# A change to a kernel

A Trainium2 kernel in Tile for eight cores. Each change is traced through the code before it is run; then its result is given, and at the end why.

## The inputs

From the reference program:

~~~python
kernel_name = 'mk_recurrent_d1_jaxref_r4_c27aff'
~~~

The reference program's inputs, by name, type and shape, before any split over the cores:

~~~text
L0_attn_hidden_states: bfloat16 [2, 2048, 1024]
L0_attn_w_qkv: bfloat16 [1536, 1024]
L0_attn_b_qkv: bfloat16 [1536]
L0_attn_w_dense: bfloat16 [1024, 1024]
L0_attn_b_dense: bfloat16 [1024]
L0_ffn_W: bfloat16 [1024, 1024]
L0_ffn_b: bfloat16 [1024]
L0_ffn_A: bfloat16 [1024, 32]
L0_ffn_Bmat: bfloat16 [32, 1024]
L0_ffn_LiMEs: bfloat16 [8, 32]
~~~

## The kernel

This version passes the check below.

~~~python
import numpy as np
import ml_dtypes
import concourse.tile as tile
import concourse.bass as bass
from concourse import mybir
A = mybir.AluOpType
F = mybir.ActivationFunctionType
BF = mybir.dt.bfloat16
F32 = mybir.dt.float32
PSUM = bass.MemoryType.PSUM
X = mybir.AxisListType.X
GROUPS = [list(range(8))]
S = 2048
CH = 256
def input_shard_spec():
    return {
        "L0_attn_w_qkv": (("core_b", "hbm"), None),
        "L0_attn_b_qkv": (("core_b", "hbm"),),
    }
def _consts():
    d = np.arange(0, 32, 2, dtype=np.float32) / 32
    inv = 1.0 / (np.float32(1000000.0) ** d)
    fr = np.outer(np.arange(S, dtype=np.float32), inv)
    emb = np.concatenate([fr, fr], -1).T
    cos = np.tile(np.cos(emb), (4, 1))
    sin = np.tile(np.sin(emb), (4, 1))
    eye = np.eye(128, dtype=np.float32)
    rot32 = np.zeros((32, 32), np.float32)
    for m in range(32):
        if m < 16:
            rot32[m + 16, m] = -1.0
        else:
            rot32[m - 16, m] = 1.0
    rot = np.kron(np.eye(4, dtype=np.float32), rot32)
    reps = []
    for g in range(2):
        r = np.zeros((128, 128), np.float32)
        p = np.zeros((128, 128), np.float32)
        r[32 * g : 32 * g + 32] = np.tile(np.eye(32, dtype=np.float32), (1, 4))
        p[32 * g : 32 * g + 32] = np.tile(rot32, (1, 4))
        reps += [r, p]
    mats = np.concatenate([eye, rot] + reps, 1)
    bf = ml_dtypes.bfloat16
    return mats.astype(bf), np.stack([cos, sin], 1).astype(bf)
def _segments(c):
    q0 = 2 * c
    whole = [(j, 0, 256, 0, False) for j in range(max(0, q0 - 6), q0)]
    segs = [(q0, 0, 128, 0, True), (q0, 128, 128, 0, False), (q0 + 1, 128, 128, 0, True)]
    if c < 4:
        return segs + whole
    j = q0 - 7
    segs.append((j, 0, 128, 0, False))
    segs += whole
    segs.append((j, 128, 128 if c in (5, 7) else 64, 64, False))
    segs.append((j - 1, 0, 64, 64, False))
    if c >= 6:
        segs.append((3, 0, 256, 64, False))
    return segs
def _slots(c):
    slots, cur, used = [], [], 0
    for kt, q, n, p0, tri in _segments(c):
        while n:
            take = min(n, 512 - used)
            cur.append((kt, q, take, p0, tri, used))
            used += take
            q += take
            n -= take
            if used == 512:
                slots.append((cur, used))
                cur, used = [], 0
    if cur:
        slots.append((cur, used))
    return slots
NORM2_SAFE = 1.5625
BIAS_SAFE = 0.5
PAIR_FROM = 5
MIN_FILL = 1.2
PE_SLOW = 1.24
class _Clock:
    def __init__(self):
        self.pe = self.act = self.dve = self.dma = 0.0
    def mm(self, cost, ready=0.0):
        self.pe = max(self.pe, ready) + cost * PE_SLOW
        return self.pe
    def on(self, eng, cost, ready):
        t = max(getattr(self, eng), ready + 0.1) + cost
        setattr(self, eng, t)
        return t
    def load(self, kb, transpose=False):
        self.dma += kb / 284.0 + 0.12 if transpose else kb / 322.0
        return self.dma + 1.0
class _Fill:
    def __init__(self, ck):
        self.q = []
        self.ck = ck
        self.late = []
        self.cur = None
        self.forced = False
        self.warm = None
        self.hook = lambda: None
    def add(self, gen, ready=0.0, key=0):
        e = [gen, ready, key]
        self.q.append(e)
        self.q.sort(key=lambda v: v[2])
        return e
    def step(self, e):
        try:
            e[1] = next(e[0]) or 0.0
        except StopIteration:
            self.q.remove(e)
    def pull(self, until):
        while self.ck.pe + 0.25 <= until:
            e = next((e for e in self.q if e[2] == 0 and e[1] <= self.ck.pe), None)
            if e is not None:
                self.step(e)
                continue
            e = self.cur
            if e not in self.q or e[1] > self.ck.pe:
                e = self.cur = next((e for e in self.q if e[1] <= self.ck.pe), None)
            if e is None:
                t = min((e[1] for e in self.q), default=1e9)
                if t + 0.25 > until:
                    return
                self.ck.pe = t
                continue
            self.step(e)
            self.hook()
    def drain(self, e):
        self.forced = True
        while e in self.q:
            if self.warm and e[1] > self.ck.pe + 0.4:
                self.warm(int((e[1] - self.ck.pe - 0.3) / 0.08))
            self.ck.pe = max(self.ck.pe, e[1])
            self.step(e)
            self.hook()
        self.forced = False
    def run_late(self, now):
        due = [v for v in self.late if v[0] <= now]
        self.late = [v for v in self.late if v[0] > now]
        for _, f in due:
            f()
def kernel(tc, ins, outs):
    nc = tc.nc
    x = ins["L0_attn_hidden_states"]
    wqkv, bqkv = ins["L0_attn_w_qkv"], ins["L0_attn_b_qkv"]
    wd, bd = ins["L0_attn_w_dense"], ins["L0_attn_b_dense"]
    W, b, Am, Bm, Li = (ins["L0_ffn_" + k] for k in ("W", "b", "A", "Bmat", "LiMEs"))
    out = outs[0]
    mats_np, cs_np = _consts()
    mats_d = nc.inline_tensor(mats_np, name="mats_c")
    cs_d = nc.inline_tensor(cs_np, name="cossin_c")
    pid = nc.sync.partition_id()
    bq_i = pid // 4
    ET = mybir.EngineType
    from contextlib import ExitStack
    with ExitStack() as st:
        P1 = st.enter_context(tc.tile_pool(name="p1", bufs=1))
        P2 = st.enter_context(tc.tile_pool(name="p2", bufs=2))
        P3 = st.enter_context(tc.tile_pool(name="p3", bufs=3))
        P4 = st.enter_context(tc.tile_pool(name="p4", bufs=4))
        PP = st.enter_context(tc.tile_pool(name="pp", bufs=3))
        PS = st.enter_context(tc.tile_pool(name="psnd", bufs=5))
        ps_s = st.enter_context(tc.tile_pool(name="ps_s", bufs=5, space=PSUM))
        ps_c = st.enter_context(tc.tile_pool(name="ps_c", bufs=1, space=PSUM))
        ps_m = st.enter_context(tc.tile_pool(name="ps_m", bufs=2, space=PSUM))
        st.enter_context(tc.manual_schedule(engines={ET.PE, ET.Activation, ET.SP, ET.DVE, ET.Pool}))
        mats = P1.tile([128, 768], BF, name="mats")
        eye, rot = mats[:, 0:128], mats[:, 128:256]
        neg = P1.tile([128, 33], BF, name="neg")
        rep = [(mats[:, 256 + 256 * g : 384 + 256 * g], mats[:, 384 + 256 * g : 512 + 256 * g]) for g in range(2)]
        wqT = P1.tile([128, 8, 384], BF, name="wqT")
        wkv = P1.tile([128, 8, 4, 32], BF, name="wkv")
        wrow = P1.tile([128, 384], BF, name="wrow")
        QT = [P1.tile([128, S], BF, name=f"QT{g}") for g in range(2)]
        KT = [P1.tile([128, S], BF, name=f"KT{g}") for g in range(2)]
        V = P1.tile([128, 16, 64], BF, name="V")
        xoT = P1.tile([128, 8, 512], BF, name="xoT")
        WT = P1.tile([128, 8, 1024], BF, name="WT")
        wdT = P1.tile([128, 8, 1024], BF, name="wdT")
        AW = P1.tile([128, 8, 40], BF, name="AW")
        LiT = P1.tile([32, 8], BF, name="LiT")
        LiS = P1.tile([8, 32], BF, name="LiS")
        Baug = P1.tile([128, 1024], BF, name="Baug")
        pick = P1.tile([128, 32], BF, name="pick")
        Vz = P1.tile([128, 8, 64], BF, name="Vz")
        onesz = P1.tile([128, 32], BF, name="onesz")
        rowsb = [P1.tile([128, 512], BF, name=f"rows{i}") for i in range(2)]
        b8 = P1.tile([1, 8], BF, name="b8")
        zpT = P1.tile([128, 512], BF, name="zpT")
        zT = P1.tile([32, 512], BF, name="zT")
        u_t = P1.tile([128, 8, 512], BF, name="u_t")
        xres = P1.tile([128, 8, 512], BF, name="xres")
        xo = [u_t[:, 2 * i : 2 * i + 2, :].rearrange("p a f -> p (a f)") for i in range(4)]
        ones = P1.tile([128, 128], BF, name="ones")
        tril = P1.tile([128, 128], BF, name="tril")
        mhalf = P1.tile([128, 4], F32, name="mhalf")
        rall = P1.tile([128, 16, 8], F32, name="rall")
        mxs = P1.tile([128, 8, 3], F32, name="mxs")
        mx = P1.tile([128, 3], F32, name="mx")
        bqr = P1.tile([1, 384], BF, name="bqr", tag="T")
        gr = P1.tile([128, 4], F32, name="gr")
        bnd = P1.tile([1, 1], F32, name="bnd")
        unsafe = P1.tile([1, 1], mybir.dt.int32, name="unsafe")
        UNITS = [(0, 256), (256, 256), (512, 512), (1024, 512), (1536, 512)]
        nu = len(UNITS)
        stb = [P1.tile([128, n // 128, 128], BF, name=f"stb{i}") for i, (r, n) in enumerate(UNITS)]
        cst = {}
        xt = {}
        ck = _Clock()
        ck.dma = 0.8
        at = {}
        fill = _Fill(ck)
        dq = []
        def dve_work(lead=1.0):
            while dq and ck.dve < ck.pe + lead and dq[0][0] <= max(ck.dve, ck.pe) + 0.1:
                dq.pop(0)[1]()
        fill.hook = dve_work
        def load_x(u):
            r0, n = UNITS[u]
            xt[u] = []
            for r in range(r0, r0 + n, 256):
                t_ = P4.tile([128, 2, 1024], BF, name="xt", tag="xt")
                nc.sync.dma_start(t_[:], x[bass.ds(bq_i, 1), r : r + 256, :].rearrange("o (n p) d -> p (o n) d", p=128))
                xt[u] += [t_[:, 0, :], t_[:, 1, :]]
                at["x", u, (r - r0) // 256] = ck.load(512)
        xTs = {}
        def load_xT(u):
            r0, n = UNITS[u]
            xTs[u] = P3.tile([128, 8, 512], BF, name="xT", tag="xT")[:, :, 0:n]
            nc.sync.dma_start_transpose(xTs[u], x[bass.ds(bq_i, 1), r0 : r0 + n, :].rearrange("o t d -> (o t) d"))
            at["xT", u] = ck.load(2 * n, True)
        def load_cs(u, eng):
            r0, n = UNITS[u]
            cst[u] = P2.tile([128, 2, 512], BF, name="cst", tag="cst")[:, :, 0:n]
            eng.dma_start(cst[u], cs_d[:, :, r0 : r0 + n])
            at["cs", u] = ck.load(n / 2)
        load_x(0)
        nc.sync.dma_start_transpose(wqT[:], wqkv[:, :])
        at["wq"] = ck.load(768, True)
        load_xT(0)
        nc.sync.dma_start(mats[:], mats_d[:, :])
        at["mats"] = ck.load(200)
        load_cs(0, nc.sync)
        bq2 = bqkv[:].rearrange("(o g c) -> o g c", o=1, g=2)
        nc.gpsimd.memset(ones[:], 1.0)
        nc.gpsimd.memset(mhalf[:], -0.5)
        nc.gpsimd.memset(neg[:], 0.0)
        nc.gpsimd.memset(neg[:, 0:2], -1.0)
        nc.gpsimd.memset(neg[:, 32:33], -1.0)
        nc.gpsimd.memset(wrow[:], 0.0)
        nc.scalar.dma_start(wrow[2:3, 0:256].rearrange("p (g c) -> p g c", g=2), bq2[:, :, 0:128])
        nc.scalar.dma_start(wrow[2:3, 256:384].rearrange("p (a g c) -> p a g c", a=2, g=2)[:, 0], bq2[:, :, 128:160])
        nc.scalar.dma_start(wrow[2:3, 256:384].rearrange("p (a g c) -> p a g c", a=2, g=2)[:, 1], bq2[:, :, 160:192])
        load_x(1)
        load_xT(1)
        nc.sync.dma_start(bqr[:], bqkv[:].unsqueeze(0))
        load_cs(1, nc.sync)
        load_x(2)
        load_xT(2)
        load_cs(2, nc.sync)
        load_x(3)
        load_xT(3)
        load_cs(3, nc.sync)
        for s_ in stb:
            nc.gpsimd.memset(s_[:], 0.0)
        nc.gpsimd.affine_select(tril[:], ones[:], [[1, 128]], A.is_ge, 0.0, base=0, channel_multiplier=-1)
        for r_ in rowsb:
            nc.gpsimd.memset(r_[:], 0.0)
        nc.gpsimd.memset(zpT[:], 0.0)
        nc.gpsimd.memset(zpT[32:33, :], 1.0)
        nc.gpsimd.memset(Baug[:], 0.0)
        nc.gpsimd.memset(pick[:], 0.0)
        nc.gpsimd.memset(pick[64:65, :], 1.0)
        nc.gpsimd.memset(Vz[0:64, :, :], 0.0)
        nc.gpsimd.memset(onesz[0:64, :], 0.0)
        nc.gpsimd.memset(onesz[64:128, :], 1.0)
        whi = P2.tile([128, 512], BF, name="whi", tag="raw")[0:33, 0:384]
        nc.gpsimd.memset(gr[:], 0.0)
        def proj_sums():
            wv4 = wqT[:].rearrange("p k (g c) -> p k g c", g=2)
            nc.gpsimd.tensor_copy(wkv[:, :, 0:2, :], wv4[:, :, :, 128:160])
            nc.gpsimd.tensor_copy(wkv[:, :, 2:4, :], wv4[:, :, :, 160:192])
            pws = ps_m.tile([128, 512], F32, name="pws", tag="m")
            for k in range(8):
                nc.tensor.matmul(pws[0:33, 0:256], lhsT=neg[:], rhs=wv4[:, k, :, 0:128], start=(k == 0), stop=False, skip_group_check=True)
            for k in range(8):
                nc.tensor.matmul(pws[0:33, 256:384], lhsT=neg[:], rhs=wkv[:, k, :, :].rearrange("p a c -> p (a c)"), start=False, stop=(k == 7), skip_group_check=True)
            ck.mm(1.5, at["wq"])
            nc.scalar.copy(whi[32:33, :], pws[32:33, 0:384])
            nc.scalar.copy(wrow[0:2, :], pws[0:2, 0:384])
            nc.vector.tensor_tensor(wrow[32:33, :], pws[32:33, 0:384], whi[32:33, :], op=A.subtract)
        def score_bound():
            pg = ps_m.tile([128, 4, 32], F32, name="pgram", tag="m")
            for k in range(8):
                for a in range(3):
                    for h in range(4):
                        w = wqT[:, k, 192 * a + 32 * h : 192 * a + 32 * h + 32] if a < 2 else wkv[:, k, h, :]
                        nc.tensor.matmul(pg[32 * h : 32 * h + 32, a, :], lhsT=w, rhs=w, start=(k == 0 and a == 0), stop=(k == 7 and a == 2),
                                         tile_position=(0, 32 * h), skip_group_check=True)
                ck.mm(0.06)
                if k < 7:
                    yield
            nc.vector.tensor_reduce(gr[:, 0:3], pg[:, 0:3, :], axis=X, op=A.add, apply_absolute_value=True)
            nc.vector.tensor_reduce(gr[0:1, 3:4], bqr[:], axis=X, op=A.max, apply_absolute_value=True)
            nc.vector.tensor_scalar(gr[0:1, 3:4], gr[0:1, 3:4], NORM2_SAFE / BIAS_SAFE, None, op0=A.mult)
            nc.vector.tensor_reduce(mx[:, 2:3], gr[:], axis=X, op=A.max)
            ck.on("dve", 0.5, ck.pe)
        def warm(n, pool=ps_c, tag="cd"):
            pw_ = pool.tile([128, 512], F32, name="warm", tag=tag)
            for _ in range(n):
                nc.tensor.matmul(pw_[:, 0:128], lhsT=ones[:], rhs=ones[:], start=True, stop=True)
        rstd = [P1.tile([128, n // 128], F32, name=f"rs{i}") for i, (r, n) in enumerate(UNITS)]
        rsb = [P1.tile([128, n // 128], BF, name=f"rsb{i}") for i, (r, n) in enumerate(UNITS)]
        def ln_stats(src, mv):
            stt = P3.tile([128, 2, 6], F32, name="stt", tag="stt")
            for k in range(2):
                nc.vector.bn_stats(stt[:, k, :], src[:, 512 * k : 512 * k + 512])
            nc.vector.bn_aggr(mv, stt[:])
        def stats(u):
            nt = UNITS[u][1] // 128
            E = nc.vector if u < 2 else nc.gpsimd
            mv = P3.tile([128, 4, 2], F32, name="mv", tag="mv")
            ve = P3.tile([128, 4], F32, name="ve", tag="ve")
            stt = {}
            def act_tile(i):
                nb = P3.tile([128, 1], F32, name="nb", tag="nb")
                jk = P2.tile([128, 1024], BF, name="jk", tag="xn")
                nc.scalar.activation(jk[:], xt[u][i], F.Copy, scale=-1.0 / 32768, accum_out=nb[:])
                nc.scalar.activation(jk[:], xt[u][i], F.Square, scale=1.0 / 32, bias=nb[:], accum_out=mv[:, i, 1:2])
                E.tensor_scalar(mv[:, i, 0:1], nb[:], -32.0, None, op0=A.mult)
                at["sa", u] = ck.on("act", 1.9, at["x", u, i // 2])
            def half(i, k):
                if k == 0 and 0 < u < 4 and max(ck.act, at["x", u, i // 2]) + 2.2 < max(ck.dve, at["x", u, i // 2]) + 1.3:
                    stt[i] = None
                    act_tile(i)
                elif k == 0:
                    stt[i] = P3.tile([128, 2, 6], F32, name="stt", tag="stt")
                if stt[i] is not None:
                    nc.vector.bn_stats(stt[i][:, k, :], xt[u][i][:, 512 * k : 512 * k + 512])
                    ck.on("dve", 0.61, at["x", u, i // 2])
                    if k == 1:
                        nc.vector.bn_aggr(mv[:, i, :], stt[i][:])
                        ck.dve += 0.2
                if i < nt - 1 or k == 0:
                    return
                s_, v = stb[u], ve[:, 0:nt]
                E.tensor_scalar(v, mv[:, 0:nt, 1], 1e-5, None, op0=A.add)
                nc.gpsimd.tensor_tensor(rstd[u][:], v, mhalf[:, 0:nt], op=A.pow)
                E.tensor_copy(s_[:, :, 0], mv[:, 0:nt, 0])
                E.tensor_copy(s_[:, :, 32], mv[:, 0:nt, 0])
                E.tensor_tensor(s_[:, :, 1], mv[:, 0:nt, 0], s_[:, :, 0], op=A.subtract)
                E.tensor_copy(rsb[u][:], rstd[u][:])
                E.tensor_tensor(s_[:, :, 2], v, rstd[u][:], op=A.mult)
                at["st", u] = max(ck.dve, at.get(("sa", u), 0.0)) + (1.5 if u < 2 else 2.3)
            for i in range(nt):
                for k in range(2):
                    dq.append((at["x", u, i // 2], lambda i=i, k=k: half(i, k)))
        def prep(u):
            r0, n = UNITS[u]
            nt = n // 128
            tok = slice(r0, r0 + n)
            first = u < 2
            fsm = n / 2400.0
            pst, ptag = (ps_s, "sc") if u == 0 else (ps_m, "m")
            def evac(o, i, ready, rate=1.0):
                ca, cd_ = 0.05 + n / 1200, 0.07 + rate * n / 960
                if max(ck.act, ready) + ca <= max(ck.dve, ready) + cd_:
                    nc.scalar.copy(o, i)
                    return ck.on("act", ca, ready)
                nc.vector.tensor_copy(o, i)
                return ck.on("dve", cd_, ready)
            def scaled(dst, src, ready):
                m = src.shape[0]
                if ck.act + 0.05 + n / 1200 < max(ck.dve, ready) + n / 1600:
                    raw = P2.tile([128, 512], BF, name="raw", tag="raw")[0:m, 0:n]
                    nc.scalar.copy(raw, src)
                    ready, src = ck.on("act", 0.05 + n / 1200, ready), raw
                    c1 = 0.07 + n / 1920
                else:
                    c1 = tt
                nc.vector.tensor_tensor(dst[:, 1, 0:n], src, sin[0:m, :], op=A.mult)
                nc.vector.tensor_tensor(dst[:, 0, 0:n], src, cos[0:m, :], op=A.mult)
                return ck.on("dve", 2 * c1, max(ready, tcr))
            tt = 0.07 + n / 960
            def have_stats():
                while ("st", u) not in at:
                    if fill.forced:
                        dq.pop(0)[1]()
                    else:
                        yield max(ck.pe + 0.5, at["x", u, nt // 2 - 1])
                yield max(at["st", u], at["mats"])
            late = u < 2
            cos = sin = rows = tcr = None
            def per_token():
                nonlocal cos, sin, rows, tcr
                pt = pst.tile([128, 2, 512], BF, name="pt", tag=ptag)
                for i in range(nt):
                    nc.tensor.transpose(pt[:, 0, 128 * i : 128 * i + 128], stb[u][:, i, :], eye)
                    nc.tensor.transpose(pt[:, 1, 128 * i : 128 * i + 128], rsb[u][:, i : i + 1].to_broadcast([128, 128]), eye)
                t = ck.mm(0.1 * nt)
                rows = rowsb[u % 2]
                rB = P2.tile([128, 512], BF, name="rB", tag="rB")
                crs = P2.tile([128, 2, 512], BF, name="crs", tag="crs")
                t = evac(rB[:, 0:n], pt[:, 1, 0:n], t, 0.5)
                evac(rows[0:33, 0:n], pt[0:33, 0, 0:n], t, 0.5)
                E = nc.vector if first else nc.gpsimd
                for a in range(2):
                    E.tensor_tensor(crs[:, a, 0:n], cst[u][:, a, :], rB[:, 0:n], op=A.mult)
                tcr = ck.on("dve", 0.14 + n / 960, t) if first else t + 2.4
                cos, sin = crs[:, 0, 0:n], crs[:, 1, 0:n]
            if not late:
                yield from have_stats()
                per_token()
            def gap():
                if u == 0 and dq and dq[0][0] < ck.dve + 0.3:
                    dq.pop(0)[1]()
            yield at["xT", u]
            pk = pst.tile([128, 512], F32, name="pk", tag=ptag)[:, 0:n]
            for k in range(8):
                nc.tensor.matmul(pk, lhsT=wkv[:, k, :, :].rearrange("p a c -> p (a c)"), rhs=xTs[u][:, k, :], start=(k == 0), stop=False)
                ck.mm(fsm)
                yield
            if late:
                yield from have_stats()
                per_token()
                gap()
            nc.tensor.matmul(pk, lhsT=wrow[:, 256:384], rhs=rows[:, 0:n], start=False, stop=True)
            t = ck.mm(fsm)
            tk = P2.tile([128, 2, 512], BF, name="tk", tag="tk")
            vT = P2.tile([128, 512], BF, name="vT", tag="vT")
            tvr = evac(vT[:, 0:n], pk, t)
            tkr = scaled(tk, pk, t)
            gap()
            yield
            pqs = {}
            def q_proj(g):
                pq = pst.tile([128, 512], F32, name="pq", tag=ptag)[:, 0:n]
                for k in range(8):
                    nc.tensor.matmul(pq, lhsT=wqT[:, k, 192 * g : 192 * g + 128], rhs=xTs[u][:, k, :], start=(k == 0), stop=False)
                    ck.mm(fsm)
                    yield
                nc.tensor.matmul(pq, lhsT=wrow[:, 128 * g : 128 * g + 128], rhs=rows[:, 0:n], start=False, stop=True)
                t = ck.mm(fsm)
                tq = P2.tile([128, 2, 512], BF, name="tq", tag="tq")
                pqs[g] = tq, scaled(tq, pq, t)
                if g == 0:
                    gap()
                yield
            kfree = {}
            def k_rep(g):
                pr = pst.tile([128, 512], F32, name="pr", tag=ptag)[:, 0:n]
                nc.tensor.matmul(pr, lhsT=rep[g][0], rhs=tk[:, 0, 0:n], start=True, stop=False)
                nc.tensor.matmul(pr, lhsT=rep[g][1], rhs=tk[:, 1, 0:n], start=False, stop=True)
                t = ck.mm(2 * fsm)
                at["k", u, g] = evac(KT[g][:, tok], pr, t)
            def q_rot(g):
                p2 = pst.tile([128, 512], F32, name="p2", tag=ptag)[:, 0:n]
                nc.tensor.matmul(p2, lhsT=rot, rhs=pqs[g][0][:, 1, 0:n], start=True, stop=True)
                t = ck.mm(fsm)
                nc.vector.tensor_tensor(QT[g][:, tok], p2, pqs[g][0][:, 0, 0:n], op=A.add)
                at["q", u, g] = ck.on("dve", tt, t)
            def v_tr():
                pv = pst.tile([128, 4, 128], BF, name="pv", tag=ptag)
                for i in range(nt):
                    nc.tensor.transpose(pv[:, i, :], vT[:, 128 * i : 128 * i + 128], eye)
                t = ck.mm(0.05 * nt)
                nc.vector.tensor_tensor(V[:, r0 // 128 : r0 // 128 + nt, :], pv[:, 0:nt, 64:128], rstd[u][:].unsqueeze(2).to_broadcast([128, nt, 64]), op=A.mult)
                ck.on("dve", 0.3, t)
                if r0 < 1024:
                    kt = slice(r0 // 128, r0 // 128 + nt)
                    nc.gpsimd.tensor_copy(Vz[64:128, kt, :], V[64:128, kt, :])
            yield from q_proj(0)
            yield from q_proj(1)
            yield max(tkr, pqs[0][1] - 0.8)
            k_rep(0)
            yield
            k_rep(1)
            yield pqs[0][1]
            q_rot(0)
            yield max(tvr, pqs[1][1] - 0.3)
            v_tr()
            yield pqs[1][1]
            q_rot(1)
        own = {}
        def own_stats(i):
            mv = P4.tile([128, 2], F32, name="mvo", tag="mvo")
            rs = P4.tile([128, 1], F32, name="rso", tag="rso")
            ln_stats(xo[i], mv[:])
            nc.gpsimd.tensor_scalar(rs[:], mv[:, 1:2], 1e-5, None, op0=A.add)
            nc.gpsimd.tensor_tensor(rs[:], rs[:], mhalf[:, 0:1], op=A.pow)
            own[i] = mv, rs
            ck.on("dve", 1.29, at["xo"])
        def own_apply(i):
            mv, rs = own[i]
            xn = P2.tile([128, 1024], BF, name="xn", tag="xn")
            nc.vector.tensor_scalar(xn[:], xo[i], mv[:, 0:1], rs[:], op0=A.subtract, op1=A.mult)
            nc.sync.dma_start_transpose(xoT[:, :, 128 * i : 128 * i + 128], xn[:])
            ck.on("dve", 0.46, at["xo"])
            ck.load(256, True)
        def load_own():
            for bb in range(2):
                for h in range(2):
                    src = x[bb, 1024 * h : 1024 * h + 1024, :].rearrange("(c s t) d -> s c t d", s=8, t=32)[bass.ds(pid, 1)]
                    nc.sync.dma_start(xo[2 * bb + h], src.rearrange("s c t d -> (s c) t d"))
                    at["xo"] = ck.load(256)
        def load_res():
            for bb in range(2):
                for o in range(2):
                    j = 32 * (2 * bb + o)
                    src = x[bb, :, 512 * o : 512 * o + 512].rearrange("(c s t) d -> s t c d", s=8, t=32)[bass.ds(pid, 1)]
                    nc.sync.dma_start(xres[j : j + 32, :, :], src.rearrange("s t c d -> (s t) c d"))
        def load_small():
            nc.sync.dma_start(AW[:, :, 0:32], Am[:, :].rearrange("(k p) r -> p k r", p=128))
            nc.sync.dma_start(LiS[:], Li[:, :])
            nc.sync.dma_start(Baug[0:32, :], Bm[:, :])
            nc.sync.dma_start(Baug[32:33, :], b[:].unsqueeze(0))
            nc.sync.dma_start(Baug[64:65, :], bd[:].unsqueeze(0))
            nc.sync.dma_start(b8[:], b[0:8].unsqueeze(0))
        def router():
            yield max(at["wd"], at["W"], at["small"]) + 2.0
            for i, t_ in enumerate((xTs[4][:, 0, 510:512], wdT[:, 7, 1022:1024], xTs[3][:, 0, 510:512])):
                nc.gpsimd.tensor_copy(mxs[:, i, 0:2], t_)
            nc.gpsimd.tensor_copy(AW[:, :, 32:40], WT[:, :, 0:8])
            eyef = P1.tile([128, 128], F32, name="eyef")
            nc.gpsimd.tensor_copy(eyef[:], eye)
            onef = P1.tile([2, 128], F32, name="onef")
            nc.gpsimd.memset(onef[:], 1.0)
            pl = ps_m.tile([32, 8], BF, name="pl", tag="m")
            nc.tensor.transpose(pl[:], LiS[:], eye[0:8, 0:8])
            nc.vector.tensor_copy(LiT[:], pl[:])
            pz = ps_m.tile([32, 512], F32, name="pz", tag="m")
            for k in range(8):
                nc.tensor.matmul(pz[:], lhsT=AW[:, k, 0:32], rhs=xoT[:, k, :], start=(k == 0), stop=(k == 7))
                ck.mm(0.22)
                yield
            nc.vector.tensor_copy(zT[:], pz[:])
            xa = xoT[:].rearrange("p k (a two) -> p k a two", two=2)
            za = zT[:].rearrange("p (a two) -> p a two", two=2)
            hs = P1.tile([128, 2, 2, 8], F32, name="hs")
            yield ck.on("dve", 0.8, ck.pe) + 0.8
            fill.drain(bound[0])
            for u in range(2):
                ph = ps_m.tile([128, 16], F32, name="ph", tag="m")
                for k in range(8):
                    nc.tensor.matmul(ph[:, 0:8], lhsT=xa[:, k, 128 * u : 128 * u + 128, 1], rhs=AW[:, k, 32:40], start=(k == 0), stop=False)
                nc.tensor.matmul(ph[:, 0:8], lhsT=ones[0:1, :], rhs=b8[:], start=False, stop=True)
                nc.tensor.matmul(ph[:, 8:16], lhsT=za[:, 128 * u : 128 * u + 128, 1], rhs=LiT[:], start=True, stop=True)
                nc.vector.tensor_copy(hs[:, u, :, :].rearrange("p a e -> p (a e)"), ph[:])
                ck.mm(0.4)
                yield
            for a in range(2):
                nc.vector.tensor_reduce(mx[:, a : a + 1], hs[:, :, a, :], axis=mybir.AxisListType.XY, op=A.max, apply_absolute_value=True)
            with tc.collective(replica_groups=GROUPS, shared_outs=[mxs[:]], sems=1) as cc:
                (recv,) = cc.sems
                n = cc.remote_dma_broadcast_einops(mxs[:], mx[:], remote_sem=recv, repeat="R p f -> S p R f")
                cc.wait_inc(recv, n, acquire=[mxs[:]])
            yield max(ck.pe, ck.dve) + 4.5
            mg = P1.tile([128, 3], F32, name="mg")
            nc.vector.tensor_reduce(mg[:], mxs[:].rearrange("p r a -> p a r"), axis=X, op=A.max)
            pm = ps_m.tile([3, 128], F32, name="pm", tag="m")
            nc.tensor.transpose(pm[:], mg[:], eyef[:])
            m2 = P1.tile([3, 1], F32, name="m2")
            nc.vector.tensor_reduce(m2[:], pm[:], axis=X, op=A.max)
            nc.vector.tensor_scalar(m2[:], m2[:], 1e-6, None, op0=A.max)
            nc.gpsimd.dma_start(bnd[:], m2[2:3, :])
            nc.gpsimd.tensor_scalar(unsafe[:], bnd[:], NORM2_SAFE, None, op0=A.is_gt)
            r2 = P1.tile([2, 1], F32, name="r2")
            nc.vector.reciprocal(r2[:], m2[0:2, :])
            dg = P1.tile([2, 2], F32, name="dg")
            nc.vector.tensor_scalar(dg[:], eyef[0:2, 0:2], r2[:], 0.5, op0=A.mult, op1=A.mult)
            yield ck.on("dve", 0.8, ck.pe) + 0.8
            pb = ps_m.tile([128, 2], F32, name="pb", tag="m")
            nc.tensor.matmul(pb[:], lhsT=onef[:], rhs=dg[:], start=True, stop=True)
            sc2 = P1.tile([128, 2], F32, name="sc2")
            nc.vector.tensor_copy(sc2[:], pb[:])
            lg = P1.tile([128, 2, 8], F32, name="lg")
            nc.vector.tensor_scalar(lg[:], hs[:, :, 0, :], sc2[:, 0:1], None, op0=A.mult)
            nc.vector.scalar_tensor_tensor(lg[:], hs[:, :, 1, :], sc2[:, 1:2], lg[:], op0=A.mult, op1=A.add)
            m8 = P1.tile([128, 2, 8], F32, name="m8")
            sm = P1.tile([128, 2, 1], F32, name="sm")
            nc.vector.tensor_reduce(sm[:], lg[:], axis=X, op=A.max)
            nc.vector.tensor_tensor(lg[:], lg[:], sm[:].to_broadcast([128, 2, 8]), op=A.subtract)
            yield ck.on("dve", 0.8, ck.pe) + 0.8
            nc.scalar.activation(lg[:], lg[:], F.Exp)
            nc.vector.tensor_reduce(sm[:], lg[:], axis=X, op=A.add)
            nc.vector.reciprocal(sm[:], sm[:])
            nc.vector.tensor_tensor(lg[:], lg[:], sm[:].to_broadcast([128, 2, 8]), op=A.mult)
            for u in range(2):
                nc.vector.max(m8[:, u, :], lg[:, u, :])
            mk = P1.tile([128, 2, 8], F32, name="mk")
            nc.vector.tensor_tensor(mk[:], lg[:], m8[:, :, 1:2].to_broadcast([128, 2, 8]), op=A.subtract)
            yield ck.on("dve", 0.8, ck.pe) + 0.8
            nc.scalar.activation(mk[:], mk[:], F.Exp, scale=-2.0)
            nc.vector.tensor_scalar(mk[:], mk[:], 1.0, None, op0=A.add)
            nc.vector.reciprocal(mk[:], mk[:])
            nc.vector.tensor_tensor(mk[:], mk[:], lg[:], op=A.mult)
            nc.vector.tensor_reduce(sm[:], mk[:], axis=X, op=A.add)
            nc.vector.tensor_scalar(sm[:], sm[:], 1e-9, None, op0=A.add)
            nc.vector.reciprocal(sm[:], sm[:])
            wb = P1.tile([128, 2, 8], BF, name="wb")
            nc.vector.tensor_tensor(wb[:], mk[:], sm[:].to_broadcast([128, 2, 8]), op=A.mult)
            yield ck.on("dve", 0.8, ck.pe) + 0.8
            pw = ps_m.tile([8, 2, 128], BF, name="pw", tag="m")
            for u in range(2):
                nc.tensor.transpose(pw[:, u, :], wb[:, u, :], eye)
            wT = P1.tile([8, 256], BF, name="wT")
            nc.vector.tensor_scalar(wT[:], pw[:].rearrange("p u a -> p (u a)"), 0.5, None, op0=A.mult)
            yield ck.on("dve", 0.8, ck.pe) + 0.8
            pp = ps_m.tile([32, 256], F32, name="pp", tag="m")
            nc.tensor.matmul(pp[:], lhsT=LiS[:], rhs=wT[:], start=True, stop=True)
            nc.vector.tensor_tensor(zpT[0:32, :].rearrange("p (a two) -> p a two", two=2), za,
                                    pp[:].unsqueeze(2).to_broadcast([32, 256, 2]), op=A.mult)
            ck.on("dve", 0.6, ck.pe)
            routed.append(True)
            for c in range(8):
                if c in half:
                    gates[c] = fill.add(gate(c), ck.pe + 1.0, 100 + 10 * c)
                elif c not in started:
                    gates[c] = early[c]
                    early[c][2] = 100 + 10 * c
            fill.q.sort(key=lambda v: v[2])
        TILES4 = [(bb, o, 32 * (2 * bb + o), slice(512 * o, 512 * o + 512)) for bb in range(2) for o in range(2)]
        def gate(c):
            pg = ps_m.tile([128, 512], F32, name="pg", tag="m")
            ahead = not routed
            started.add(c)
            if c not in half:
                for k in range(8):
                    for bb, o, j, oc in TILES4:
                        tk_ = slice(256 * bb + 32 * c, 256 * bb + 32 * c + 32)
                        nc.tensor.matmul(pg[j : j + 32, :], lhsT=xoT[:, k, tk_], rhs=WT[:, k, oc], start=(k == 0), stop=(ahead and k == 7), tile_position=(0, j), skip_group_check=True)
                    ck.mm(0.22)
                    if k < 7:
                        yield
            if ahead:
                nc.vector.tensor_copy(u_t[:, c, :], pg[:])
                ck.on("dve", 0.6, ck.pe)
                half.add(c)
                if routed:
                    gates[c] = fill.add(gate(c), ck.dve, 100 + 10 * c)
                return
            for bb, o, j, oc in TILES4:
                tk_ = slice(256 * bb + 32 * c, 256 * bb + 32 * c + 32)
                nc.tensor.matmul(pg[j : j + 32, :], lhsT=zpT[:, tk_], rhs=Baug[:, oc], start=(c in half), stop=True, tile_position=(0, j), skip_group_check=True)
            ck.mm(0.22)
            t = ck.pe
            if c in half:
                nc.vector.tensor_tensor(pg[:], pg[:], u_t[:, c, :], op=A.add)
                t = ck.on("dve", 0.6, t)
            def act():
                th = P2.tile([128, 512], F32, name="th", tag="th")
                nc.scalar.activation(th[:], pg[:], F.Tanh, scale=0.5)
                e = ck.on("act", 0.48, t)
                def mul():
                    nc.vector.scalar_tensor_tensor(u_t[:, c, :], th[:], 1.0, pg[:], op0=A.add, op1=A.mult)
                    ck.on("dve", 0.6, e)
                fill.late.append((e, mul))
            fill.late.append((t, act))
        half, started, routed, early = set(), set(), [], {}
        def gates_ahead():
            for c in range(8):
                early[c] = fill.add(gate(c), max(at["W"], ck.dma) + 3.0, 119 + 0.1 * c)
        sends, recvs, gates, done = {}, {}, {}, set()
        def exchange(c, g=None):
            snd = sends[c] if g is None else sends[c, g]
            w = 64 if g is None else 32
            rcv = P4.tile([128, 8, w], BF, name="rcv", tag="rcv")
            with tc.collective(replica_groups=GROUPS, shared_outs=[rcv[:]], sems=1) as cc:
                (recv,) = cc.sems
                n = cc.remote_dma_broadcast_einops(rcv[:], snd[:].rearrange("p s w -> p (s w)"), remote_sem=recv, rearrange="R p (S c) -> S p R c")
                cc.wait_inc(recv, n, acquire=[rcv[:]])
            if g is None:
                recvs[c, 0], recvs[c, 1] = rcv[:, :, 0:32], rcv[:, :, 32:64]
            else:
                recvs[c, g] = rcv[:]
        def dense(pd, c, k, cols=slice(0, 512)):
            for bb, o, j, oc in TILES4:
                w = slice(oc.start + cols.start, oc.start + cols.stop)
                lhsT, rhs = (pick[:], Baug[:, w]) if k is None else (recvs[c, k % 2][:, 4 * bb + k // 2, :], wdT[:, k, w])
                nc.tensor.matmul(pd[j : j + 32, 0 : cols.stop - cols.start], lhsT=lhsT, rhs=rhs, start=(k is None), stop=(k == 7), tile_position=(0, j), skip_group_check=True)
            ck.mm(0.22 * (cols.stop - cols.start) / 512)
        def gated(c):
            while c not in gates:
                yield ck.pe + 2.0
            fill.drain(gates[c])
            while fill.late:
                fill.run_late(1e9)
        def store(c, og, cs_, eng):
            for bb, o, j, oc in TILES4:
                dst = out[bb, CH * c : CH * c + CH, 512 * o + cs_.start : 512 * o + cs_.stop].rearrange("(r t) d -> t r d", t=32)
                eng[o].dma_start(dst, og[j : j + 32, :, cs_])
        def finish(c):
            yield from gated(c)
            pd = ps_m.tile([128, 512], F32, name="pd", tag="m")
            for k in [None] + list(range(8)):
                dense(pd, c, k)
                if k != 7:
                    yield
            tf = P2.tile([128, 512], F32, name="tf", tag="tf")
            ot = P2.tile([128, 512], BF, name="ot", tag="ot")
            og = P3.tile([128, 8, 512], BF, name="og", tag="xT")
            nc.vector.scalar_tensor_tensor(tf[:], pd[:], 0.5, u_t[:, c, :], op0=A.mult, op1=A.mult)
            nc.gpsimd.tensor_tensor(ot[:], tf[:], xres[:, c, :], op=A.add)
            with tc.collective(replica_groups=GROUPS, shared_outs=[og[:]], sems=1) as cc:
                (recv,) = cc.sems
                n = cc.remote_dma_broadcast_einops(og[:], ot[:], remote_sem=recv, repeat="R p f -> S p R f")
                cc.wait_inc(recv, n, acquire=[og[:]])
            store(c, og, slice(0, 512), (nc.sync, nc.sync))
            done.add(c)
            ck.on("dve", 0.6, ck.pe)
        def finish_first(c):
            while not fill.forced and (len(fill.q) > 1 or fill.late):
                yield ck.pe + 0.5
            yield from gated(c)
            for cs_ in halves:
                pd = ps_m.tile([128, 512], F32, name="pd", tag="m")
                last_pd.append(pd)
                for k in (None, 0, 2, 4, 6):
                    dense(pd, c, k, cs_)
                    if k == 2:
                        yield
        def finish_last(c):
            tf = P2.tile([128, 512], F32, name="tf", tag="tf")
            ot = P2.tile([128, 512], BF, name="ot", tag="ot")
            og = P3.tile([128, 8, 512], BF, name="og", tag="xT")
            for pd, cs_ in zip(last_pd, halves):
                for k in (1, 3, 5, 7):
                    dense(pd, c, k, cs_)
            for pd, cs_ in zip(last_pd, halves):
                nc.vector.scalar_tensor_tensor(tf[:, cs_], pd[:, 0:256], 0.5, u_t[:, c, cs_], op0=A.mult, op1=A.mult)
                nc.vector.tensor_tensor(ot[:, cs_], tf[:, cs_], xres[:, c, cs_], op=A.add)
            with tc.collective(replica_groups=GROUPS, shared_outs=[og[:]], sems=2) as cc:
                ns = [cc.remote_dma_broadcast_einops(og[:, :, cs_], ot[:, cs_], remote_sem=sem, repeat="R p f -> S p R f")
                      for cs_, sem in zip(halves, cc.sems)]
                for cs_, sem, n in zip(halves, cc.sems, ns):
                    cc.wait_inc(sem, n, acquire=[og[:, :, cs_]])
            for cs_ in halves:
                store(c, og, cs_, (nc.sync, nc.scalar))
            done.add(c)
        last_pd, halves = [], [slice(256 * p, 256 * p + 256) for p in range(2)]
        steps = []
        for c in range(8):
            for g in range(2):
                sl = _slots(c)
                for si, (pieces, w) in enumerate(sl):
                    steps.append((c, g, si, len(sl), pieces, w))
        N = len(steps)
        Pt, cds = {}, {}
        def qk(s):
            c, g, si, ns, pieces, w = steps[s]
            scs = [ps_s.tile([128, 512], F32, name="sc", tag="sc") for _ in range(4)]
            for kt, q, n, p0, tri, col in pieces:
                for h in range(4):
                    r = slice(32 * h, 32 * h + 32)
                    nc.tensor.matmul(scs[h][:, col : col + n], lhsT=KT[g][r, 128 * kt : 128 * kt + 128],
                                     rhs=QT[g][r, CH * c + q : CH * c + q + n], start=True, stop=True, tile_position=(32 * h, 0))
            return scs
        def ex(s, scs):
            c, g, si, ns, pieces, w = steps[s]
            P = PP.tile([128, 4, 512], BF, name="P", tag="P")
            for h in range(4):
                nc.scalar.activation(P[:, h, 0:w], scs[h][:, 0:w], F.Exp, scale=1.0 / 32)
            for kt, q, n, p0, tri, col in pieces:
                if tri and c < 4:
                    nc.gpsimd.affine_select(P[:, :, col : col + n], P[:, :, col : col + n], [[0, 4], [1, n]], A.is_ge, 0.0, base=0, channel_multiplier=-1)
            Pt[s] = P
        def mask(s):
            c, g, si, ns, pieces, w = steps[s]
            for kt, q, n, p0, tri, col in pieces:
                if tri and c >= 4:
                    d = Pt[s][:, :, col : col + n]
                    nc.vector.tensor_tensor(d, d, tril[:].unsqueeze(1).to_broadcast([128, 4, n]), op=A.mult)
                    ck.on("dve", 0.34, 0.0)
        def paired(s):
            c, g, si, ns, pieces, w = steps[s]
            return c >= PAIR_FROM and len(pieces) == 2 and all(p[2] == 256 and p[3] == 0 for p in pieces)
        sums = {}
        def den(s):
            c, g, si, ns, pieces, w = steps[s]
            for h in range(4):
                nc.tensor.matmul(cds[c, g][32 * h : 32 * h + 32, 256:512], lhsT=ones[:, 0:32], rhs=sums[s][:, h, :], start=False, stop=False,
                                 tile_position=(0, 32 * h), skip_group_check=True)
            ck.mm(0.11)
        def pv(s):
            c, g, si, ns, pieces, w = steps[s]
            if paired(s):
                sums[s] = P4.tile([128, 4, 256], BF, name="sm", tag="sm")
                nc.vector.tensor_tensor(sums[s][:], Pt[s][:, :, 0:256], Pt[s][:, :, 256:512], op=A.add)
                ck.on("dve", 0.6, 0.0)
            if si == 0:
                cds[c, g] = ps_c.tile([128, 512], F32, name="cd", tag="cd")
            cd = cds[c, g]
            for pi, (kt, q, n, p0, tri, col) in enumerate(pieces):
                first = si == 0 and pi == 0
                last = si == ns - 1 and pi == len(pieces) - 1
                for which in range(1 if paired(s) else 2):
                    for h in range(4):
                        v_, o_ = (Vz, onesz) if p0 else (V, ones)
                        lhsT = v_[:, kt, 32 * g : 32 * g + 32] if which == 0 else o_[:, 0:32]
                        nc.tensor.matmul(cd[32 * h : 32 * h + 32, 256 * which + q : 256 * which + q + n], lhsT=lhsT,
                                         rhs=Pt[s][:, h, col : col + n], start=(first and which == 0), stop=(last and which == 1),
                                         tile_position=(0, 32 * h), skip_group_check=True)
            ck.mm(0.09 + w * (1 if paired(s) else 2) / 2400)
            if s and paired(s - 1):
                den(s - 1)
            if si == ns - 1:
                ck.on("dve", 1.3, ck.pe)
                if c == 7:
                    sends[c, g] = PS.tile([128, 8, 32], BF, name="snd", tag="snd")
                    dst = sends[c, g][:]
                else:
                    if g == 0:
                        sends[c] = PS.tile([128, 8, 64], BF, name="snd", tag="snd")
                    dst = sends[c][:, :, 32 * g : 32 * g + 32]
                T = P1.tile([128, 256], F32, name="T", tag="T")
                R = rall[:, 2 * c + g, :]
                RT = P1.tile([128, 256], F32, name="RT", tag="RT")
                nc.vector.transpose(T[:], cd[:, 256:512])
                nc.vector.reciprocal(R, T[:].rearrange("p (b j) -> p b j", j=32)[:, :, 0])
                nc.vector.transpose(RT[:].rearrange("p (b j) -> p b j", j=32), R.unsqueeze(2).to_broadcast([128, 8, 32]))
                nc.vector.tensor_tensor(dst, cd[:, 0:256].rearrange("p (s t) -> p s t", t=32), RT[:].rearrange("p (s t) -> p s t", t=32), op=A.mult)
        need, bound = {}, []
        ck.pe = ck.act = 4.0
        warm(75)
        stats(0)
        while dq:
            dq.pop(0)[1]()
        proj_sums()
        stats(1)
        stats(2)
        fill.warm = lambda n: warm(n, ps_c, "cd")
        fill.hook = lambda: None
        fill.drain(fill.add(prep(0)))
        fill.hook = dve_work
        fill.warm = lambda n: warm(n, ps_s, "sc")
        dve_work()
        need[1] = fill.add(prep(1), 0.0, 1)
        need[2] = fill.add(prep(2), 0.0, 2)
        def mid_loads():
            load_own()
            nc.sync.dma_start_transpose(WT[:], W[:, :])
            at["W"] = ck.load(2048, True)
            load_x(4)
            load_xT(4)
            load_cs(4, nc.sync)
            load_small()
            at["small"] = ck.load(300)
        def late_loads():
            nc.sync.dma_start_transpose(wdT[:], wd[:, :])
            at["wd"] = ck.load(2048, True)
            load_res()
            ck.load(1024)
        def own_all():
            def last():
                own_apply(3)
                gates_ahead()
                late_loads()
                fill.add(router(), at["wd"], 0)
            for k, i in ((0, 0), (0, 1), (1, 0), (0, 2), (1, 1), (0, 3), (1, 2)):
                dq.append((max(at["xo"], 40.0), lambda k=k, i=i: (own_stats, own_apply)[k](i)))
            dq.append((max(at["xo"], 40.0), last))
        pend = []
        def launch(ready):
            t, c, g = pend.pop(0)
            if c < 7:
                exchange(c)
                fill.add(finish(c), ready, 105 + 10 * c)
            else:
                exchange(c, g)
                if g == 0:
                    fill.add(finish_first(c), ready, 200)
                else:
                    while fill.q:
                        fill.drain(fill.q[0])
                        fill.run_late(1e9)
                    warm(40, ps_s, "sc")
        scs = qk(0)
        qe = ck.mm(0.3, at["q", 0, 0])
        for s in range(N + 1):
            if s == 8:
                fill.warm = None
            if s == 1:
                stats(3)
                need[3] = fill.add(prep(3), 0.0, 3)
                bound.append(fill.add(score_bound(), 0.0, 4))
                mid_loads()
                own_all()
                stats(4)
                need[4] = fill.add(prep(4), 0.0, 118)
            w = steps[s][5] if s < N else 0
            if s < N:
                ex(s, scs)
                t2 = ck.on("act", 3 * (0.05 + w / 1200), qe)
                ck.on("act", 0.05 + w / 1200, 0.0)
            fill.run_late(ck.act)
            if s >= 1:
                mask(s - 1)
            def pv_step():
                pv(s - 1)
                c, g, si, ns, _, _ = steps[s - 1]
                if si == ns - 1 and (g == 1 or c == 7):
                    pend.append((ck.dve, c, g))
            lag = s >= 1 and s + 1 < N and steps[s - 1][2] == 0
            if s >= 1 and not lag:
                pv_step()
            while pend and "wd" in at and pend[0][0] <= ck.pe + 0.5 and ck.pe > at["wd"] + 2.0 and pend[0][1] - len(done) < 4:
                launch(max(pend[0][0], ck.pe) + 4.0)
            dve_work()
            if s + 1 < N:
                for u in range(1, nu):
                    if UNITS[u][0] < CH * steps[s + 1][0] + CH and u in need:
                        fill.drain(need[u])
                wp = steps[s - 1][5] / 1200 * PE_SLOW + 0.1 if lag else 0.0
                fill.pull(max(t2 - 0.1 - wp, ck.pe + MIN_FILL))
                if lag:
                    pv_step()
                scs = qk(s + 1)
                qe = ck.mm(0.04 + steps[s + 1][5] / 2400, t2 + 0.1)
            dve_work()
        while fill.q or pend:
            if pend:
                launch(pend[0][0] + 4.0)
            while fill.q:
                fill.drain(fill.q[0])
                fill.run_late(1e9)
        finish_last(7)
        def redo(c):
            snd = PS.tile([128, 8, 64], BF, name="snd", tag="snd")
            for g in range(2):
                for i in range(2):
                    qt = 2 * c + i
                    L = 128 * qt + 128
                    ctx = P2.tile([128, 512], BF, name="ctx", tag="ot")
                    for h in range(4):
                        r = slice(32 * h, 32 * h + 32)
                        sx = P3.tile([128, 2048], F32, name="sx", tag="xT")
                        P = PP.tile([128, 2048], BF, name="Pm", tag="P")
                        PT = P4.tile([128, 16, 128], BF, name="PT", tag="xt")
                        st_ = P2.tile([128, 4], F32, name="st_", tag="st_")
                        nc.gpsimd.memset(sx[:, 0:L], -3e38)
                        for k0 in range(0, L, 512):
                            n = min(512, L - k0)
                            ps = ps_s.tile([128, 512], F32, name="scm", tag="sc")
                            nc.tensor.matmul(ps[:, 0:n], lhsT=QT[g][r, 128 * qt : 128 * qt + 128], rhs=KT[g][r, k0 : k0 + n],
                                             start=True, stop=True, tile_position=(32 * h, 0))
                            for half in range(2):
                                qb = 2 * qt + half
                                hp = slice(64 * half, 64 * half + 64)
                                for kb in range(k0 // 64, (k0 + n) // 64):
                                    if kb <= qb and (qb - kb < 16 or (kb + 1) % 8 == 0):
                                        nc.vector.tensor_copy(sx[hp, 64 * kb : 64 * kb + 64], ps[hp, 64 * kb - k0 : 64 * kb - k0 + 64])
                        dg_ = sx[:, L - 128 : L]
                        nc.gpsimd.affine_select(dg_, dg_, [[-1, 128]], A.is_ge, -3e38, base=0, channel_multiplier=1)
                        nc.vector.tensor_reduce(st_[:, 0:1], sx[:, 0:L], axis=X, op=A.max)
                        nc.vector.tensor_scalar(st_[:, 1:2], st_[:, 0:1], -1.0 / 32, None, op0=A.mult)
                        nc.scalar.activation(P[:, 0:L], sx[:, 0:L], F.Exp, scale=1.0 / 32, bias=st_[:, 1:2])
                        nc.vector.tensor_reduce(st_[:, 2:3], P[:, 0:L], axis=X, op=A.add)
                        nc.vector.reciprocal(st_[:, 3:4], st_[:, 2:3])
                        cx = ps_c.tile([128, 512], F32, name="cx", tag="cd")
                        for kt in range(qt + 1):
                            ptm = ps_m.tile([128, 128], BF, name="ptm", tag="m")
                            nc.tensor.transpose(ptm[:], P[:, 128 * kt : 128 * kt + 128], eye)
                            nc.scalar.copy(PT[:, kt, :], ptm[:])
                        for kt in range(qt + 1):
                            nc.tensor.matmul(cx[:, 0:32], lhsT=PT[:, kt, :], rhs=V[:, kt, 32 * g : 32 * g + 32], start=(kt == 0), stop=(kt == qt))
                        nc.vector.tensor_scalar(ctx[:, r], cx[:, 0:32], st_[:, 3:4], None, op0=A.mult)
                    pc = ps_m.tile([128, 128], BF, name="pc", tag="m")
                    nc.tensor.transpose(pc[:], ctx[:, 0:128], eye)
                    nc.vector.tensor_copy(snd[:, 4 * i : 4 * i + 4, 32 * g : 32 * g + 32], pc[:].rearrange("p (s t) -> p s t", t=32))
            sends[c] = snd
            exchange(c)
            for _ in finish(c):
                pass
        flag = nc.values_load(unsafe[:], min_val=0, max_val=1)
        with tc.If(flag > 0):
            for c in range(8):
                redo(c)
~~~

## The check

Each version is built for the chip and then run in the instruction-level simulator with its race detector on. The run must end, and the outputs must be finite and agree with the reference within bounds. A version can fail by a data race, a semaphore race, a deadlock, NaN or inf, wrong values, a read of memory that it has not written, or a refusal by the build. The simulator fills memory that was never written with NaN and refuses most reads of bytes that still belong to an earlier tile. Tile gives a tile its slot at its first write; tiles of one tag take their slots in the order in which the code first writes them, while other ready work may be reordered; a deadlock over slots is found when the kernel is built. The race detector takes semaphore waits and drains, with what follows from them, as order. Queue order serves between TensorE's matmuls and transposes, except in the row-tile case below; on another engine it does not order a compute instruction's write after an earlier compute instruction's read, whatever the distance. It also counts as data races, when nothing orders them, two engines on one PSUM bank and 32-partition quadrant, reads included; two matmuls from different row tiles of one tiling mode into one bank and quadrant; and two Pool instructions in which different Q7 cores both read or both write the same 16 partitions, the cores being counted from each operand's start partition. A wait on an engine's compute instruction covers its earlier compute instructions. Most reads of SBUF or PSUM bytes last written under another tensor's name are refused, padding included.

## Change 1, to the kernel above

~~~diff
--- before.py
+++ after.py
@@ -389,7 +389,7 @@
                     else:
                         yield max(ck.pe + 0.5, at["x", u, nt // 2 - 1])
                 yield max(at["st", u], at["mats"])
-            late = u < 2
+            late = u < 3
             cos = sin = rows = tcr = None
             def per_token():
                 nonlocal cos, sin, rows, tcr
~~~

### Trace

1. The diff has one hunk. In `prep(u)`, `late = u < 2` becomes `late = u < 3`, so only `prep(2)` changes (n=512, nt=4, `pst, ptag = ps_m, "m"`, two banks). Its `have_stats()`/`per_token()` pair moves from before `yield at["xT", u]` to after the eight `pk` matmuls. The first-write order of tag "m" becomes pk, pt, and pk stays live across yields. `first = u < 2` is untouched.

2. Names. `cos`, `sin`, `rows` and `tcr` start as None, and their first uses are `rhs=rows[:, 0:n]` in the closing pk matmul and `scaled(tk, pk, t)`. Both follow `per_token()` in the late branch. `gap()` acts only for u == 0. No name is read early.

3. Accumulation. The pk group opens with start at k=0, and the pt transposes are issued before its stop matmul. Per the Trainium skill's PSUM page, a first_mm or transpose clears bits only in its own 2 KiB bank. pt is [128,2,512] bf16, exactly 2 KiB, in its own slot. pk's bits survive and the last matmul adds.

4. Slots. `prep(2)` now needs two "m" slots at once, which is all of them. If another generator held an "m" tile across a yield at that point, pt would wait for a release that comes later on the PE queue: a deadlock. Candidates include `prep(1)`, `prep(3)`, `score_bound` (pg over eight steps), and gate or router. The clock decides.

5. DMA clock: at wq=6.21, xT0=8.14, x1=10.75, xT1=12.67, x2=14.66/16.25, xT2=19.97, x3=22.36/23.95. `prep(0)` is drained alone and ends near pe=13.88. After `dve_work()`, at["st",1]=16.23 and the first unit-2 half is done. qk(0) brings pe to 14.46.

6. s=0: pull until about 15.66. `prep(1)` is first in the queue; it takes xT1 and runs all eight pk matmuls (0.132 each), pe=15.52. It never becomes unready, so `prep(2)` is not touched. qk(1) gives 16.02.

7. s=1: steps[2] has c=1, and 256 < 512 drains `need[1]` to its end, with nothing else stepping. So `prep(1)` holds nothing afterwards. During this drain the hook pops the rest of the unit-2 statistics; one tile goes to ACT, and at["st",2] becomes about 22.15+2.3=24.45. pe ends near 20.84.

8. s=1 pull: until 22.04. `prep(2)` yields 19.97, already past, and runs four pk matmuls (0.2645 each), pe=21.90. It stays `cur`. pv(0) and qk(2) follow, pe=22.72. They use ps_c and ps_s, not "m".

9. s=2 pull: until 23.92. Four more matmuls, pe=23.78, suspended with pk held. pv(1) and qk(3) give pe=24.60.

10. s=3 pull: until about 25.80. `prep(2)` enters `have_stats`; ("st",2) is in `at`, and it yields max(24.45, 8.76)=24.45, below 24.60. It remains `cur` and runs `per_token()` at once: pk and pt are the only live "m" tiles. pt is evacuated by the two `evac` calls before any later "m" tile.

11. The margin is only 0.15, so would a later statistic fail? Then `prep(3)` would be stepped first. It is not late and yields from `have_stats` without a tile. `score_bound` would then take the second slot, and its eight steps cost 0.0744 each, about 0.6. Each pull spans at least `MIN_FILL` = 1.2, so starting at the head of a pull it reaches its `tensor_reduce` and frees pg before `prep(2)` resumes. A narrow mistiming is needed for three live tiles.

12. Data sources. The pt transposes read `stb[2]` and `rsb[2]`, whose writes are traced in step 7, before them. They depend on x tiles already queued on SP, and SP's later waits (cst4 on cst2, xT3 on xT0) are not in that chain. No cycle appears. `rowsb[0]` is reused from `prep(0)`, whose readers are issued earlier and tracked by tile. crs for u=2 goes through Pool on SBUF operands, which is legal.

13. Later trips. After pt, `prep(2)` holds no "m" tile at any unready yield, since pk and each pq are evacuated before it. `score_bound` beside it makes two at most. Gate and router come only after the own work at clock 40 and beyond, past `prep(2)`, whose drain is forced at s=5. The clock shift may move later fill choices slightly; a mid-tile gate plus a drained prep still makes two. That later schedule was not traced in full.

14. Weighing. The sole real hazard is the second "m" slot for pt while pk is held. It closes with `yield max(at["st", u], at["mats"])` being already due, so `cur` stays and `per_token()` follows with no other holder. The matmuls of `prep(2)` are the same operations in another order; `scaled` chooses by the clock whether a bf16 copy comes between, so rounding may differ slightly. A pass is forecast, with slot deadlock as the residual risk.

Verdict before the run: it passes the check (chance of passing: 83 in 100).

### Result

The version deadlocked.

~~~text
concourse.bass_interp.DeadlockException: Deadlock detected!
Tile T_652 (needed by I-654, InstStreamTranspose from kernel.py::818) is waiting for a slot of tag 'T' (without tag= or offset=, a tile's tag is its name) of pool 'p1' (bufs=1); all of that tag's slots are held by bqr_158.
Tile cd_691 (needed by I-692, InstMatmult from kernel.py::800) is waiting for a slot of tag 'cd' (without tag= or offset=, a tile's tag is its name) of pool 'ps_c' (bufs=1); all of that tag's slots are held by cd_626.
Tile cst_514 (needed by I-515, InstDMACopy from kernel.py::235) is waiting for a slot of tag 'cst' (without tag= or offset=, a tile's tag is its name) of pool 'p2' (bufs=2); all of that tag's slots are held by cst_197, cst_205.
If the tiles on a line above must be live at the same time, raise bufs= for their tag or give some of them another tag.
Core 0, ins I-516, InstDMACopy from kernel.py::513 deadlocked waiting for instruction I-515, InstDMACopy from kernel.py::235 to start in instruction I-516
Core 0, ins I-517, InstDMACopy from kernel.py::514 deadlocked waiting for instruction I-516, InstDMACopy from kernel.py::513 to start in instruction I-517
Core 0, ins I-518, InstDMACopy from kernel.py::515 deadlocked waiting for instruction I-517, InstDMACopy from kernel.py::514 to start in instruction I-518
Core 0, ins I-519, InstDMACopy from kernel.py::516 deadlocked waiting for instruction I-518, InstDMACopy from kernel.py::515 to start in instruction I-519
Core 0, ins I-520, InstDMACopy from kernel.py::517 deadlocked waiting for instruction I-519, InstDMACopy from kernel.py::516 to start in instruction I-520
Core 0, ins I-521, InstDMACopy from kernel.py::518 deadlocked waiting for instruction I-520, InstDMACopy from kernel.py::517 to start in instruction I-521
Core 0, ins I-655, InstReciprocal from kernel.py::819 deadlocked waiting for instruction I-654, InstStreamTranspose from kernel.py::818 to complete in instruction I-655
[cut]
~~~

## Trying a fix

T_652 is the first `T` of `pv(0)`: its DVE transpose waits for the only slot of tag "T", held by `bqr_158`. The last reader of `bqr` is a DVE `tensor_reduce` at the end of `score_bound()`. At s=1 the pull used to find `prep(2)` waiting for statistics, so `score_bound()` ran to its end before `pv(0)`. With `late = u < 3`, `prep(2)` has ready `pk` matmuls and fills that pull. The reader then follows the transpose on DVE, and the cycle closes. The waits of cd_691 and cst_514 likely follow from the stalled DVE; the message is cut. A repair must issue the reader before `pv(0)`. Draining `bound[0]` there also keeps `pg` clear of `pk` and `pt`; a tag of its own for `bqr` would not.

~~~diff
--- before.py
+++ after.py
@@ -911,4 +911,6 @@
                     if UNITS[u][0] < CH * steps[s + 1][0] + CH and u in need:
                         fill.drain(need[u])
+                if s == 1:
+                    fill.drain(bound[0])
                 wp = steps[s - 1][5] / 1200 * PE_SLOW + 0.1 if lag else 0.0
                 fill.pull(max(t2 - 0.1 - wp, ck.pe + MIN_FILL))
~~~

At s=1 `prep(1)` is already drained and `prep(2)` holds no tile, so `score_bound()` takes one "m" slot and frees it before `pv(0)`. `bqr` is then released ahead of the first `T`. The drain adds about 0.6 to the clock, so `prep(2)` should reach its statistics after 24.45 with more room and only `pk` and `pt` live. The risk is the shifted later schedule, where another shared slot could close a cycle; none is evident. Chance of passing: 85 in 100.

The patched version passed the check.

The pass confirms that issuing all of `score_bound()` before `pv(0)` removes the deadlock; the patched version was not run on a chip. The patch cures the fault and keeps `late = u < 3`. It gives up `score_bound()` as later filler. "A repair must issue the reader before `pv(0)`" is too strong: dropping `tag="T"` from `bqr` would also break this cycle, though no run tested that or its space.

## Why change 1 failed

The rule that decides the case comes from the code and the message: `manual_schedule` names DVE, so its order stays as written, and a tile of a bufs=1 tag cannot be first written while the earlier tile's last read stands behind it on that queue. Before the change only the clock protected these lines: `prep(2)` yielded until 24.45, and all eight `score_bound` steps, about 0.6, fitted into the s=1 pull. No statement required that order.

On a chip. The build stops while the instructions are being ordered, so no program exists and nothing reaches a chip.

The trace in hindsight. Step 8 stopped short: "They use ps_c and ps_s, not "m"" is true of the PSUM tags, but the step passed over the DVE write of `T` in `pv(0)`. Its own count, four `pk` matmuls filling the s=1 pull, already showed that no `score_bound` step had been issued. The declaration `name="bqr", tag="T"` and `_segments(0)`, whose 384 columns make one slot and so make `pv(0)` a closing step, would have completed the cycle.

Step 11 assumed that `score_bound` matters only as a holder of an "m" slot, and let it run late without asking what its last read releases. Step 12's "No cycle appears" and step 14's "The sole real hazard" were therefore too wide. Step 10 reasons about s=3, which comes after the build's order is already stuck. The recounted load times of step 5 and the matmul count of step 8 hold. The hazard that the trace did name, three live "m" tiles, is not what the message reports, and the patched version passed with `late = u < 3` kept.

To carry over. When a change moves a yield or a readiness time in a clock-driven fill queue under `manual_schedule`, list which other generators lose that pull. For each one, check whether it holds the last use of a tile whose slot a first write in the main loop needs, whatever the tag's `bufs`. That use must not stand behind that write, either on the same in-order queue or through a chain of waits over several engines.
